# A change to a kernel

A Trainium2 kernel in raw Bass. Each change is traced through the code before it is run; then its result is given, and at the end why.

## The inputs

From the reference program:

~~~python
kernel_name = 'mk_adj_preln_d2_adj_r2_67c38e'
_drawn_inputs = setup_inputs
def setup_inputs(seed: int=0):
    np.random.seed(seed)
    _w = jnp.asarray
    def _rec_inputs():
        import jax
        import jax.numpy as jnp
        _gk = jax.random.key(seed)
        x = -0.006082 + 1.001 * jax.random.normal(jax.random.fold_in(_gk, 1), (8192, 64), jnp.float32)
        _w = (1.0 + jnp.arange(8192, dtype=jnp.float32)) ** (-0.5)
        _w = _w / _w.mean()
        _pij = jnp.clip(0.000244141 * _w[:, None] * _w[None, :], 0.0, 1.0)
        _a = jax.random.uniform(jax.random.fold_in(_gk, 2), (8192, 8192)) < _pij
        adj = _a.astype(jnp.int32)
        return (x, adj)
    x, adj = _rec_inputs()
    def _L0_gnn_setup():
        import jax, jax.numpy as jnp
        import numpy as np
        ALPHA = 0.2
        NEG_INF = -9000000000000000.0
        key = jax.random.key(seed)
        k1, k2, k3, k4 = jax.random.split(key, 4)
        N, F_IN, F_OUT = (512, 64, 64)
        h = jax.random.normal(k1, (N, F_IN), dtype=jnp.float32)
        adj = jax.random.randint(k2, (N, N), 0, 2, dtype=jnp.int32)
        lim_W = 1.414 * np.sqrt(6.0 / (F_IN + F_OUT))
        W = jax.random.uniform(k3, (F_IN, F_OUT), minval=-lim_W, maxval=lim_W, dtype=jnp.float32)
        lim_a = 1.414 * np.sqrt(6.0 / (2 * F_OUT + 1))
        a = jax.random.uniform(k4, (2 * F_OUT, 1), minval=-lim_a, maxval=lim_a, dtype=jnp.float32)
        return {'h': h, 'adj': adj, 'W': W, 'a': a}
    _L0_gnn_all = _L0_gnn_setup()
    _L0_gnn_in = {k: v for k, v in _L0_gnn_all.items() if k in ('W', 'a')}
    del _L0_gnn_all
    def _L1_gnn_setup():
        import jax, jax.numpy as jnp
        import numpy as np
        ALPHA = 0.2
        MASK_VAL = -9000000000000000.0
        key = jax.random.key(seed)
        k1, k2, k3 = jax.random.split(key, 3)
        N, D = (4096, 64)
        h = jax.random.normal(k1, (N, D), dtype=jnp.float32)
        adj = jax.random.randint(k2, (N, N), 0, 2, dtype=jnp.int32)
        a = jax.random.normal(k3, (2 * D, 1), dtype=jnp.float32) * (1.414 / np.sqrt(D))
        return {'h': h, 'adj': adj, 'a': a}
    _L1_gnn_all = _L1_gnn_setup()
    _L1_gnn_in = {k: v for k, v in _L1_gnn_all.items() if k in ('a',)}
    del _L1_gnn_all
    return {'x': x, 'adj': adj, 'L0_gnn_W': _L0_gnn_in['W'], 'L0_gnn_a': _L0_gnn_in['a'], 'L1_gnn_a': _L1_gnn_in['a']}
def setup_inputs(seed=0):
    import zlib
    import numpy as np
    out = dict(_drawn_inputs(seed))
    spreads = {}
    factors = {}
    for name, (base, spread) in spreads.items():
        noise = np.random.default_rng([zlib.crc32(name.encode()), seed]).standard_normal(out[name].shape)
        drawn = base * np.exp(spread * noise) if base else spread * noise
        out[name] = jnp.asarray(drawn.astype(out[name].dtype))
    for name, factor in factors.items():
        out[name] = (out[name] * factor).astype(out[name].dtype)
    return out
~~~

## The kernel

This version passes the check below. Parts that the changes do not touch are left out, as marked.

~~~python
import concourse.bass as bass
from concourse import mybir
from contextlib import ExitStack
F32 = mybir.dt.float32
F16 = mybir.dt.float16
I32 = mybir.dt.int32
U32 = mybir.dt.uint32
I16 = mybir.dt.int16
ALU = mybir.AluOpType
ACT = mybir.ActivationFunctionType
AX = mybir.AxisListType
P = 128
ALPHA = 0.2
# ... lines 14 to 16 left out
BITS = 16
# ... lines 18 to 20 left out
SEG = 4
RING = 4
HEAD_UNITS = [
# ... lines 24 to 27 left out
HEAD = len(HEAD_UNITS)
LEVELS0, LEVELS_HEAD, LEVELS_TAIL = 5, 4, 3
def units_of(t):
    return HEAD_UNITS[t] if t < HEAD else TAIL_UNITS
# ... lines 32 to 34 left out
    return sum(c for _, c in units_of(t))
# ... lines 36 to 39 left out
    for u, (_, c) in enumerate(units_of(t)):
# ... lines 41 to 45 left out
    return sum(r for r, _ in (units_of(t)[:-1] if t == 0 else units_of(t)))
# ... lines 47 to 56 left out
        self.static, self.t = t, i * RING + t
        self.par, self.ring = t % 2, t % RING
        self.pair = i * (RING // 2) + t // 2
        self.units, self.chunks, self.groups = units_of(t), chunks_of(t), groups_of(t)
        self.segments, self.levels = segments_of(t), levels_of(t)
# ... lines 62 to 64 left out
        self.segment = so_far(lambda k: len(segments_of(k)))
        self.group = so_far(groups_of)
        self.group_static = sum(groups_of(k) for k in range(t))
        self.ring_chunks = so_far(chunks_of, range(t % RING, t, RING), 1)
# ... lines 69 to 72 left out
class Window:
    def __init__(self, s, i, tiles):
        self.s, self.i, self.tiles = s, i, tiles
    def back(self, k):
        return Tile(self.s - k, self.i) if 0 <= self.s - k < self.tiles else None
def each_step(eng, tiles, lag, step, start=0):
    first = -(-(HEAD + lag) // RING) * RING
    for s in range(start, first):
        step(Window(s, 0, tiles))
    with eng.Fori(0, (tiles - first) // RING) as i:
        for s in range(first, first + RING):
            step(Window(s, i, tiles))
    for s in range(tiles, tiles + lag):
        step(Window(s, 0, tiles))
def gat_kernel(nc, x_d, adj_d, w_d, a0_d, a1_d, out_d):
    N, D = x_d.shape
    NT = N // P
# ... lines 90 to 100 left out
    R = D + 2
    RG = D + 1
    SZ = NT * D
    PIECES = 4
# ... lines 105 to 109 left out
    with ctx:
        def sb(name, shape, dt=F32):
            return ctx.enter_context(nc.sbuf_tensor(name, shape, dt))
# ... lines 113 to 116 left out
        def by_tile(ap, width=D):
            return ap.rearrange("p (t d) -> p t d", d=width)
# ... lines 119 to 121 left out
        table3 = by_tile(table[:, :], R)
# ... lines 123 to 125 left out
        agg3 = by_tile(agg[:, :])
        big_scores = agg[:, SZ - C0 * P:SZ]
        identity = sb("identity", [P, P])
        weights = sb("weights", [P, BITS * P], F16)
        before = sb("before", [P, P])
        halves, quarters = (sb(n, [P, len(HEAD_UNITS[0])]) for n in ("halves", "quarters"))
# ... lines 132 to 138 stand in the diff
        kept = sb("kept", [P, WORDS])
        found = sb("found", [P, 8 * word_rounds_of(0)])
# ... lines 141 to 161 left out
        index_all = sb("index_all", [P, NCH], U32)
        fault = sb("fault", [P, 4])
# ... lines 164 to 170 stand in the diff
        scores = [sb(f"scores{r}", [P, chunks_in(r, 1) * P]) for r in range(RING)]
        top = sb("top", [P, 8])
        shift = [sb(f"shift{b}", [P, 1]) for b in range(2)]
        den = sb("den", [P, RING])
        no_edge = sb("no_edge", [P, 2])
        rec = sb("rec", [P, 2])
        acc = sb("acc", [P, RING * D])
        acc3 = by_tile(acc[:, :])
        probsT = [sb(f"probsT{b}", [P, 512]) for b in range(2)]
        s1 = [sb(f"s1_{n}", [P, NT]) for n in range(2)]
        s1_slope = [sb(f"s1_slope{n}", [P, NT]) for n in range(2)]
# ... lines 182 to 188 left out
        h_sum = sb("h_sum", [P, 2 * D])
# ... lines 190 to 199 left out
        s2_row = adj[1][:, :].bitcast(F32)
        dense_scores = adj[0][:, :].bitcast(F32)
# ... lines 202 to 210 stand in the diff
        adj_in = [sem(f"adj_in{b}") for b in range(2)]
        casts, packs, counted = sem("signs_made"), sem("halves_packed"), sem("edges_counted")
        summed, placed, edged = sem("starts_summed"), sem("places_made"), sem("edges_packed")
        indexed, firsts = sem("indices_made"), sem("firsts_copied")
        dve_t, dve_i, dve_f = sem("dve_take_step"), sem("dve_index_step"), sem("dve_fault_step")
        fault_made, fault_sum, flag_made = sem("fault_made"), sem("fault_summed"), sem("flag_made")
        gates = sem("gate")
# ... lines 218 to 222 left out
        h_mean, h_total, s1_made, out_pairs, out_in = (sem("h_mean_summed"), sem("h_mean_made"), sem("s1_slope_made"),
                                                       sem("out_pairs_made"), sem("out_stored"))
        pool_m = sem("reach_made")
        class Table:
            def __init__(self, n):
                def s(name):
                    return sem(f"{name}_t{n}")
                self.n, self.layer = n, {0: 0, 2: 0, 3: 1}[n]
                self.step, self.act, self.var, self.root, self.h = (
# ... lines 232 to 238 stand in the diff
                    self.signals.append(sem(f"{name}_{n}"))
# ... lines 240 to 246 stand in the diff
                    s("masked"), s("dve_score_step"), s("shifted"), s("probs_made"))
                self.turned, self.turned_copied, self.group_summed = (
                    s("turned"), s("turned_copied"), s("group_summed"))
                self.copied = s("sums_copied")
        class Dense:
            def __init__(self, n, spare=None):
                def s(name):
                    return spare.signals.pop() if spare else sem(f"dense_{name}_{n}")
# ... lines 255 to 259 left out
        first_table, dense_tables = Table(0), [Table(2), Table(3)]
        layers = [Attention(0), Attention(1)]
        dense_layers = [Dense(0, layers[1]), Dense(1)]
        block = ctx.enter_context(nc.Block())
        class Steps:
# ... lines 265 to 267 left out
            def inc(self, ins):
                self.n += 1
                ins.then_inc(self.s, 1)
# ... lines 271 to 279 left out
        def gate(eng):
            eng.sem_inc(gates, 1)
# ... lines 282 to 300 left out
        def _(sp):
# ... lines 302 to 317 left out
            def dense_loads(L, B):
                sp.wait_ge(B.rows, NT // 4)
                with nc.allow_non_contiguous_dma(reason="one column, on the dense path alone"):
                    rows_dma(sp, True, s2_d[L.n], table3[:, :, D:D + 1], L.s2)
                sp.wait_ge(L.s2, 32)
                sp.dma_start(s2_row, s2_d[L.n].rearrange("n one -> one n").to_broadcast((P, N))
                             ).then_inc(L.s2, 16)
# ... lines 325 to 328 left out
                with sp.Fori(0, TAIL) as i:
                    sp.wait_ge(L.done, i + HEAD)
# ... lines 331 to 338 left out
            def step(w):
                load_tile(w)
                if w.s == 2:
                    sp.wait_ge(first_table.rows, NT // 4)
# ... lines 343 to 347 left out
            with sp.If(dense < 1):
# ... lines 349 to 359 left out
                sp.wait_ge(out_in, NT // RING * 16)
# ... lines 361 to 376 left out
        def _(pool):
            G = nc.gpsimd
            def make_consts():
                G.memset(identity[:, :], 0.0).then_inc(consts, 1)
                G.memset(before[:, :], 1.0).then_inc(consts, 1)
                pool.wait_ge(consts, 2)
                G.affine_select(out=identity[:, :], in_=identity[:, :], compare_op=ALU.not_equal, fill=1.0,
                                base=0, pattern=[[-1, P]], channel_multiplier=1).then_inc(consts, 1)
                G.affine_select(out=before[:, :], in_=before[:, :], compare_op=ALU.is_gt, fill=0.0,
                                base=0, pattern=[[1, P]], channel_multiplier=-1).then_inc(consts, 1)
                G.iota(word_no[:, :], [[1, WORDS]], base=-OFFSET, channel_multiplier=0,
# ... lines 388 to 395 stand in the diff
                    pool.wait_ge(L.group_summed, cur.groups_until(RING))
                G.tensor_copy(index[cur.ring][:, 0:cur.chunks], col(index_all, cur.chunk, cur.chunks)
                              ).then_inc(L.index_copied, 1)
                pool.wait_ge(L.index_copied, cur.t + 1)
                gate(pool)
                for c in range(cur.chunks):
                    G.indirect_dma_start(
# ... lines 403 to 408 stand in the diff
                count, first, half, mid, far = (
                    col(a, cur.unit, n) for a in (count_all, first_all, half_count, middle, reach))
                pool.wait_ge(firsts, cur.t + 1)
                gate(pool)
                c(G.tensor_tensor(half, count, halves[:, 0:n], ALU.mult))
                c.inc(G.tensor_tensor(far, half, quarters[:, 0:n], ALU.subtract))
                c(G.tensor_tensor(mid, halves[:, 0:n], half, ALU.subtract))
                c.inc(G.tensor_tensor(mid, mid, first, ALU.subtract))
            def sums(a):
# ... lines 418 to 420 left out
                pool.wait_ge(layers[0].copied, a.t + 2)
# ... lines 422 to 426 left out
                G.tensor_tensor(by_tile(pair_a[:, :]), acc3[:, r:r + 2, :],
                                rec[:, :].unsqueeze(2).to_broadcast(wide), ALU.mult).then_inc(pool_1, 1)
# ... lines 429 to 434 left out
                G.tensor_scalar(pair_b[:, :], pair_a[:, :], 0.0, None, ALU.min).then_inc(neg_made, 1)
# ... lines 436 to 444 left out
            def normal(a):
# ... lines 446 to 448 left out
                mean, var = (aggr[a.ring // 2][:, :].rearrange("p (t v) -> p t v", v=2)[:, :, k] for k in range(2))
# ... lines 450 to 458 left out
                c(G.tensor_scalar(z, z, -0.5, 1.5, ALU.mult, ALU.add))
                c(G.tensor_tensor(z, z, root, ALU.mult))
                c(G.tensor_tensor(by_tile(pair_h[:, :]), by_tile(pair_h[:, :]),
                                  z.unsqueeze(2).to_broadcast(wide), ALU.mult))
                c(G.tensor_scalar(pair_h[:, :], pair_h[:, :], 0.0, None, ALU.max))
                G.tensor_copy(table3[:, bass.ds(a.t, 2), 0:D], by_tile(pair_h[:, :])).then_inc(h_made, 1)
                c(G.tensor_tensor(h_sum[:, :], h_sum[:, :], pair_h[:, :], ALU.add))
# ... lines 466 to 475 stand in the diff
                    sums(w.back(7))
                if w.s % 2 == 0 and w.back(12):
                    normal(w.back(12))
# ... lines 479 to 484 stand in the diff
            pool.wait_ge(flag_made, 1)
            dense = pool.value_load(flag[0:1, 0:1], min_val=0, max_val=1)
            with pool.If(dense < 1):
                pool.wait_ge(pair_out, NT // 2 * 16)
                each_step(pool, NT, RING, step2)
        @block.scalar
        def _(act):
            A = nc.scalar
            def roots(B, k, n):
                at = slice(k * (NT // n), (k + 1) * (NT // n))
                act.wait_ge(B.var, k + 1)
                A.activation(stat[:, NT:2 * NT][:, at], stat[:, 0:NT][:, at], ACT.Ln, bias=eps[:, :]
                             ).then_inc(B.act, 1)
                act.wait_ge(B.act, k + 1)
                A.activation(stat[:, 2 * NT:3 * NT][:, at], stat[:, NT:2 * NT][:, at], ACT.Exp, scale=-0.5
                             ).then_inc(B.root, 1)
            def turn_weights(B):
                act.wait_ge(B.wT_ps, 1)
                A.copy(wT[:, :], sum_ps[0:D, 0:D]).then_inc(B.wT, 1)
                act.wait_ge(B.wa_ps, 1)
                A.copy(w_sb[:, D:R], sum_ps[0:D, 64:66]).then_inc(B.wa, 1)
            def make_table(B, quads):
                for q in quads:
                    act.wait_ge(B.hT_ps, q + 1)
                    if q >= 2:
                        act.wait_ge(B.rows_ps, q - 1)
                    A.copy(hT[q % 2][:, :], hT_ps[q % 2][0:D, :]).then_inc(B.hT, 1)
                    act.wait_ge(B.rows_ps, q + 1)
                    four = slice(4 * q, 4 * q + 4)
                    if B.layer == 0:
                        A.copy(table3[:, four, :], by_tile(rows_ps[q % 2][:, 0:4 * R], R)).then_inc(B.rows, 1)
                    else:
                        A.copy(table3[:, four, D:R], by_tile(rows_ps[q % 2][:, 0:8], 2)).then_inc(B.rows, 1)
            def mean(B):
                act.wait_ge(B.mean_ps, 1)
                A.copy(mean_row[B.layer][:, :], sum_ps[:, 0:D]).then_inc(B.mean, 1)
            def cast(cur, h):
                if h == 0:
                    act.wait_ge(adj_in[cur.par], cur.pair * 16 + 16)
                    if cur.static >= 2:
                        act.wait_ge(counted, cur.t - 1)
                if cur.static >= 1:
                    act.wait_ge(packs, cur.t * 2 - 1 + h)
                gate(act)
                A.activation(signs[h][:, :], adj[cur.par][:, h * HALF:(h + 1) * HALF], ACT.Sign,
                             accum_out=degree[cur.par][:, h:h + 1]).then_inc(casts, 1)
            def probs(L, t):
                act.wait_ge(L.shifted, t.t + 1)
                if t.static >= RING:
                    if L.n == 0:
                        act.wait_ge(recs, t.pair * 3 - 3)
                    else:
                        act.wait_ge(out_pairs, t.pair - 1)
                gate(act)
# ... lines 539 to 548 stand in the diff
                if t.static or k:
                    act.wait_ge(L.masked, g)
                act.wait_ge(L.s2_spread, g + 1)
                gate(act)
                A.activation(slope[:, 0:w], s2_ps[:, 0:w], ACT.Identity, bias=col(s1_slope[L.n], t.t),
                             scale=ALPHA).then_inc(L.slope_made, 1)
                A.activation(mask[:, 0:w], edge_no[:, KMAX + e0:KMAX + e0 + w], ACT.Abs,
                             bias=col(middle, t.unit + u)).then_inc(L.distance_made, 1)
            def copy_turned(L, t, k):
                chunks, buffer = place_of_group(t, k)
                n = len(chunks) * P
                act.wait_ge(L.turned, t.group + (k + 1))
                if t.group_static + k >= 2:
                    act.wait_ge(L.group_summed, t.group + k - 1)
# ... lines 563 to 588 stand in the diff
                    A.activation(pair_b[:, :], pair_b[:, :], ACT.Exp).then_inc(exp_made, 1)
                if w.s % 2 == 0 and w.back(12):
                    a = w.back(12)
                    root = root2[a.ring // 2][:, :]
# ... lines 593 to 595 left out
                    gate(act)
                    A.activation(root, aggr[a.ring // 2][:, :].rearrange("p (t v) -> p t v", v=2)[:, :, 1],
                                 ACT.Ln, bias=eps[:, :]).then_inc(act_r, 1)
                    act.wait_ge(act_r, a.pair + 1)
# ... lines 600 to 618 stand in the diff
                    gate(act)
                    A.activation(dense_scores, dense_scores, ACT.Exp, bias=shift[0][:, :],
                                 accum_out=den[:, 0:1]).then_inc(L.probs, 1)
# ... lines 622 to 641 stand in the diff
            with act.If(dense < 1):
                act.wait_ge(dots_made, NT // 2 * 4)
                A.mul(s1_slope[1][:, :], s1[1][:, :], ALPHA).then_inc(s1_made, 1)
# ... lines 645 to 651 stand in the diff
                    if L.n == 0:
                        turn_weights(B)
                    make_table(B, range(NT // 4))
                    mean(B)
                    dense_attend(L)
                    if L.n == 0:
                        act.wait_ge(L.neg, 1)
                        A.activation(exp_b, exp_b, ACT.Exp).then_inc(L.exp, 1)
        @block.vector
        def _(dve):
            V = nc.vector
            def make_consts():
                c = Steps(dve, dve_c)
                c.inc(V.memset(eps[:, :], EPS))
                c.inc(V.memset(mean_of[:, :], 1.0 / N))
                at = 0
                for t in range(HEAD):
                    for _, chunks in units_of(t):
                        c.inc(V.memset(room[:, at:at + 1], float(chunks * P)))
# ... lines 671 to 678 stand in the diff
                c.wait()
                return c.n
            def normalise(B, k, n, src3, centred3, square3, out3):
                at, m = slice(k * (NT // n), (k + 1) * (NT // n)), NT // n
                c = Steps(dve, B.step, 12 * k)
                var, _, y, z, mean = (stat[:, j * NT:(j + 1) * NT][:, at] for j in range(5))
# ... lines 685 to 691 left out
                V.tensor_scalar(var, var, 1.0 / D, None, ALU.mult).then_inc(B.var, 1)
# ... lines 693 to 703 left out
            def take(cur, between):
# ... lines 705 to 758 left out
                if cur.static >= 2:
                    dve.wait_ge(edged, cur.unit - len(units_of(cur.static - 1)))
# ... lines 761 to 773 left out
                V.scalar_tensor_tensor(out=col(missed, cur.t), in0=d[:, 0:1], scalar=d[:, 1:2],
                                       in1=found_n, op0=ALU.add, op1=ALU.subtract).then_inc(counted, 1)
                assert c.n == take_steps(cur.static), (cur.static, c.n, take_steps(cur.static))
            def index_of(t):
                dve.wait_ge(edged, t.unit + len(t.units))
                if t.static:
                    dve.wait_ge(indexed, t.t)
# ... lines 781 to 799 left out
            def score(L, cur):
                sc = scores_of(cur)
                for k, (u, c0, e0, n) in enumerate(cur.segments):
# ... lines 803 to 809 left out
                    V.tensor_scalar(mask[:, 0:w], mask[:, 0:w], col(reach, cur.unit + u), MASKED,
                                    ALU.is_gt, ALU.mult).then_inc(L.dve, 1)
                    yield
                    if k == 0 and cur.static >= RING:
                        dve.wait_ge(L.turned, cur.groups_until(RING))
# ... lines 815 to 826 left out
                if len(cur.segments) > 1:
                    m = top[:, 7:8]
                    V.tensor_reduce(m, top[:, 0:len(cur.segments)], AX.X, ALU.max).then_inc(L.dve, 1)
                    yield
                    dve.wait_ge(L.dve, cur.score_step + score_steps(cur.static))
                if cur.static >= 2:
                    dve.wait_ge(L.probs, cur.t - 1)
                V.tensor_scalar(shift[cur.par][:, :], m, -1.0, None, ALU.mult).then_inc(L.shifted, 1)
                yield
            def copy_sum(L, t):
                dve.wait_ge(L.group_summed, t.group + t.groups)
                if L.n == 0 and t.static >= RING:
                    dve.wait_ge(neg_made, t.pair - 1)
                V.tensor_copy(acc3[:, t.ring:t.ring + 1, :], sum_ps[:, 0:D].unsqueeze(1)
                              ).then_inc(L.copied, 1)
            def reciprocals(L, a, s, base):
                d = den[:, a.ring:a.ring + 2]
                dve.wait_ge(L.probs, a.t + 2)
# ... lines 845 to 847 left out
                V.tensor_tensor(rec[:, :], d, no_edge[:, :], ALU.add).then_inc(s, 1)
# ... lines 849 to 852 left out
            def variance(a):
# ... lines 854 to 864 left out
                V.bn_aggr(aggr[a.ring // 2][:, 0:2], stats[:, 0:6]).then_inc(dve_v, 1)
                V.bn_aggr(aggr[a.ring // 2][:, 2:4], stats[:, 6:12]).then_inc(var_made, 1)
# ... lines 867 to 880 left out
            def others(w):
                L = layers[0]
                if w.back(3):
                    if w.s == 3:
                        dve.wait_ge(s1_made, 2)
# ... lines 886 to 895 left out
                if w.s % 2 and w.back(13):
# ... lines 897 to 903 stand in the diff
                for _ in pieces:
# ... lines 905 to 924 left out
            def finish(a):
                wide = (P, 2, D)
                c = Steps(dve, out_step, a.pair * 6)
                for _ in reciprocals(layers[1], a, out_step, a.pair * 6):
                    pass
                c.n = 3
                c.wait()
                c.inc(V.tensor_tensor(by_tile(pair_a[:, :]), acc3[:, a.ring:a.ring + 2, :],
                                      rec[:, :].unsqueeze(2).to_broadcast(wide), ALU.mult))
                c(V.tensor_tensor(by_tile(pair_b[:, :]), no_edge[:, :].unsqueeze(2).to_broadcast(wide),
                                  mean_row[1][:, :].unsqueeze(1).to_broadcast(wide), ALU.mult))
                c(V.tensor_tensor(pair_a[:, :], pair_a[:, :], pair_b[:, :], ALU.add))
                x = tiles_of(x3, a.t, 2)
                V.scalar_tensor_tensor(out=x, in0=by_tile(pair_a[:, :]), scalar=0.0, in1=x, op0=ALU.max,
                                       op1=ALU.add).then_inc(out_pairs, 1)
# ... lines 940 to 953 stand in the diff
                per_tile = 1 + 3 * (N // BLK) + 1 + 2
                with dve.Fori(0, NT) as i:
                    c = Steps(dve, L.dve, i * per_tile)
                    dve.wait_ge(L.adj, i * 16 + 16)
                    c(V.tensor_scalar(dense_scores, adj[0][:, :], 0.0, MASKED, ALU.is_le, ALU.mult))
# ... lines 959 to 972 left out
                    for q in range(NT // 4):
                        dve.wait_ge(L.turned, i * (NT // 4) + (q + 1))
                        V.tensor_copy(probsT[0][:, :], turned_ps[:, :]).then_inc(L.copied, 1)
                    dve.wait_ge(L.summed, i + 1)
# ... lines 977 to 993 left out
            for k in range(PIECES):
                normalise(first_table, k, PIECES, x3, agg3, table3[:, :, 0:D], agg3)
            each_step(dve, NT, 13, step)
            judge()
# ... lines 998 to 1008 stand in the diff
                    dense_divide(L, c)
# ... lines 1010 to 1020 left out
                    else:
                        dve.wait_ge(L.x_in, 16)
                        V.scalar_tensor_tensor(out=agg[:, :], in0=agg[:, :], scalar=0.0, in1=x_b,
                                               op0=ALU.max, op1=ALU.add).then_inc(L.x_out, 1)
        @block.tensor
        def _(pe):
            T = nc.tensor
            def turn_weights(B):
                T.transpose(sum_ps[0:D, 0:D], w_sb[:, 0:D], identity[0:D, 0:D]).then_inc(B.wT_ps, 1)
# ... lines 1030 to 1033 left out
            def make_table(B, quads, pieces):
                rhs, n = (w_sb[:, :], R) if B.layer == 0 else (a_sb[:, 2:4], 2)
                for q in quads:
                    pe.wait_ge(B.h, q * pieces // (NT // 4) + 1)
                    if q >= 2:
                        pe.wait_ge(B.hT, q - 1)
                    for k in range(4):
                        t = 4 * q + k
                        h = agg3[:, t, :] if B.layer == 0 else table3[:, t, 0:D]
                        last = T.transpose(hT_ps[q % 2][0:D, k * P:(k + 1) * P], h, identity[:, :])
                    last.then_inc(B.hT_ps, 1)
                    pe.wait_ge(B.hT, q + 1)
                    if q >= 2:
                        pe.wait_ge(B.rows, q - 1)
                    for k in range(4):
                        last = T.matmul(rows_ps[q % 2][:, n * k:n * k + n], hT[q % 2][:, k * P:(k + 1) * P],
# ... lines 1050 to 1060 stand in the diff
                    pe.wait_ge(counted, cur.t - 1)
                for b in range(BITS // 2):
                    bit = h * (BITS // 2) + b
                    last = T.matmul(packed[cur.par][:, :], weights[:, bit * P:(bit + 1) * P],
                                    signs[h][:, b * WORDS:(b + 1) * WORDS], start=(bit == 0),
                                    stop=(bit == BITS - 1))
                last.then_inc(packs, 1)
            def starts(t):
                pe.wait_ge(counted, t.t + 1)
                nu = len(t.units)
                T.matmul(starts_ps[:, 0:nu], before[:, :], col(count_all, t.unit, nu), start=True,
                         stop=True).then_inc(summed, 1)
            def pack_edges(t):
                slot, chunk = 0, 0
                for u, (r, chunks) in enumerate(t.units):
                    pe.wait_ge(placed, t.unit + (u + 1))
                    for c in range(chunks):
                        at = 2 * (chunk + c)
                        for k in range(8 * r):
                            src = 8 * r - k + c * P
                            last = T.matmul(edges_ps[:, at:at + 2], place[:, src:src + P],
                                            values[t.par][:, 2 * (slot + k):2 * (slot + k) + 2],
                                            start=(k == 0), stop=(k == 8 * r - 1))
# ... lines 1084 to 1106 stand in the diff
                if t.static or k:
                    pe.wait_ge(L.turned_copied, t.group + k)
                chunks, _ = place_of_group(t, k)
                sc = scores_of(t)
                for c in chunks:
                    last = T.transpose(turned_ps[:, (c % 4) * P:(c % 4 + 1) * P],
                                       sc[:, c * P:(c + 1) * P], identity[:, :])
                last.then_inc(L.turned, 1)
            def sum_rows(L, t):
                for k in range(t.groups):
                    if k:
                        turn_probs(L, t, k)
                    chunks, buffer = place_of_group(t, k)
                    pe.wait_ge(L.turned_copied, t.group + (k + 1))
                    if k == 0 and t.static:
                        pe.wait_ge(L.copied, t.t)
                    for c in chunks:
                        last = T.matmul(sum_ps[:, 0:D], buffer[:, (c % 4) * P:(c % 4 + 1) * P],
                                        rows[t.ring][:, c * RG:c * RG + D], start=(c == 0),
# ... lines 1126 to 1166 stand in the diff
                return sc[:, HEAD * P:N].rearrange("p (k t) -> p t k", t=TAIL)[:, c - HEAD, :]
            def dense_attend(L):
                with pe.Fori(0, NT) as i:
                    pe.wait_ge(L.probs, i + 1)
                    for q in range(NT // 4):
                        for k in range(4):
                            last = T.transpose(turned_ps[:, k * P:(k + 1) * P],
                                               chunk_of(dense_scores, 4 * q + k), identity[:, :])
                        last.then_inc(L.turned, 1)
                        pe.wait_ge(L.copied, i * (NT // 4) + (q + 1))
                        for k in range(4):
                            c = 4 * q + k
                            last = T.matmul(sum_ps[:, 0:D], probsT[0][:, k * P:(k + 1) * P],
                                            table3[:, c, 0:D], start=(c == 0), stop=(c == NT - 1))
                    last.then_inc(L.summed, 1)
            B = first_table
# ... lines 1183 to 1196 stand in the diff
                     ).then_inc(fault_sum, 1)
            pe.wait_ge(flag_made, 1)
            dense = pe.value_load(flag[0:1, 0:1], min_val=0, max_val=1)
            with pe.If(dense < 1):
                pe.wait_ge(pool_3, NT // 2 * 9)
                for k in range(2):
                    last = T.matmul(sum_ps[:, 0:D], mean_of[:, :], h_sum[:, k * D:(k + 1) * D],
# ... lines 1204 to 1210 stand in the diff
                        pe.wait_ge(B.h, 1)
                        turn_weights(B)
                    make_table(B, range(NT // 4), 1)
                    mean(B)
                    pe.wait_ge(B.mean, 1)
# ... lines 1216 to 1228 left out
~~~

## The check

Each version is built for the chip and then run in the instruction-level simulator with its race detector on. The run must end, and the outputs must be finite and agree with the reference within bounds. A version can fail by a data race, a semaphore race, a deadlock, NaN or inf, wrong values, a read of memory that it has not written, or a refusal by the build. The simulator fills memory that was never written with NaN and refuses most reads of bytes that still belong to an earlier tile.

## Change 1, to the kernel above

~~~diff
--- before.py
+++ after.py
@@ -132,7 +132,7 @@
         mean_of = sb("mean_of", [P, P])
         word_no = sb("word_no", [P, WORDS])
         edge_no = sb("edge_no", [P, KMAX + EMAX], I16)
-        select = sb("select", [SEG, SEG * P])
+        ones = sb("ones", [P, P])
         room = sb("room", [P, NU])
         eps = sb("eps", [P, 1])
         keys = sb("keys", [P, WORDS])
@@ -164,7 +164,7 @@
         flag = sb("flag", [1, 1], I32)
         index = [sb(f"index{r}", [P, chunks_in(r, 0)], U32) for r in range(RING)]
         rows = [sb(f"rows{r}", [P, chunks_in(r, 0) * RG]) for r in range(RING)]
-        s2T = sb("s2T", [SEG, P])
+        diagonal = sb("diagonal", [P, SEG * P])
         slope = sb("slope", [P, SEG * P])
         mask = sb("mask", [P, SEG * P])
         leaky = sb("leaky", [P, SEG * P])
@@ -202,9 +202,9 @@
         def ps(name, shape):
             return ctx.enter_context(nc.psum_tensor(name, shape, F32))
         packed = [ps(f"packed{b}", [P, WORDS]) for b in range(2)]
-        starts_ps, edges_ps, s2T_ps = ps("starts_ps", [P, 512]), ps("edges_ps", [P, 512]), ps("s2T_ps", [P, 512])
+        starts_ps, edges_ps, spare_ps = ps("starts_ps", [P, 512]), ps("edges_ps", [P, 512]), ps("spare_ps", [P, 512])
         s2_ps, turned_ps, sum_ps = ps("s2_ps", [P, 512]), ps("turned_ps", [P, 512]), ps("sum_ps", [P, 512])
-        hT_ps = [turned_ps, s2T_ps]
+        hT_ps = [turned_ps, spare_ps]
         rows_ps = [s2_ps, edges_ps]
         consts, dve_c = sem("consts_made"), sem("dve_const_step")
         x_in, w_in, x_again = sem("x_in"), sem("w_in"), sem("x_again")
@@ -232,7 +232,7 @@
                     s("dve_step"), s("act_step"), s("var_made"), s("root_made"), s("h_made"))
                 self.wT_ps, self.wT, self.wa_ps, self.wa = s("wT_ps"), s("wT"), s("wa_ps"), s("wa")
                 self.hT_ps, self.hT, self.rows_ps, self.rows = s("hT_ps"), s("hT"), s("rows_ps"), s("rows")
-                self.mean_ps, self.mean, self.stored = s("mean_ps"), s("mean"), s("stored")
+                self.summed, self.mean_ps, self.mean, self.stored = s("summed"), s("mean_ps"), s("mean"), s("stored")
         class Attention:
             def __init__(self, n):
                 def s(name):
@@ -240,7 +240,7 @@
                     return self.signals[-1]
                 self.n, self.signals = n, []
                 self.index_copied, self.rows_in = s("index_copied"), [s(f"rows_in{r}") for r in range(RING)]
-                self.s2T_turned, self.s2T_made, self.s2_spread = s("s2T_turned"), s("s2T_made"), s("s2_spread")
+                self.diagonal_made, self.s2_spread = s("diagonal_made"), s("s2_spread")
                 self.slope_made, self.distance_made, self.s2_read = (
                     s("slope_made"), s("distance_made"), s("s2_read"))
                 self.masked, self.dve, self.shifted, self.probs = (
@@ -388,8 +388,8 @@
                        allow_small_or_imprecise_dtypes=True).then_inc(consts, 1)
                 G.iota(edge_no[:, :], [[1, KMAX + EMAX]], base=-KMAX, channel_multiplier=0,
                        allow_small_or_imprecise_dtypes=True).then_inc(consts, 1)
-                G.memset(h_sum[:, :], 0.0).then_inc(consts, 1)
                 G.memset(halves[:, :], 0.5).then_inc(consts, 1)
+                G.memset(ones[:, :], 1.0).then_inc(consts, 1)
                 G.memset(quarters[:, :], 0.25).then_inc(consts, 1)
             def gather(L, cur):
                 if cur.static >= RING:
@@ -403,6 +403,17 @@
                         rows[cur.ring][:, c * RG:(c + 1) * RG], None, table_d[L.n],
                         bass.IndirectOffsetOnAxis(ap=index[cur.ring][:, c:c + 1], axis=0)
                     ).then_inc(L.rows_in[cur.ring], 16)
+            def diagonals(L, t):
+                pool.wait_ge(L.rows_in[t.ring], (t.ring_chunks + t.chunks) * 16)
+                gate(pool)
+                for k, (u, c0, e0, n) in enumerate(t.segments):
+                    if t.static or k:
+                        pool.wait_ge(L.s2_spread, t.segment + k)
+                        gate(pool)
+                    s2 = by_tile(rows[t.ring][:, c0 * RG:(c0 + n) * RG], RG)[:, :, D:D + 1]
+                    G.tensor_tensor(by_tile(diagonal[:, 0:n * P], P), s2.to_broadcast((P, n, P)),
+                                    identity[:, :].unsqueeze(1).to_broadcast((P, n, P)), ALU.mult
+                                    ).then_inc(L.diagonal_made, 1)
             def reach_of(cur):
                 n = len(cur.units)
                 c = Steps(pool, pool_m, cur.t * 4, gated=True)
@@ -466,10 +477,15 @@
             def step(w):
                 if w.back(1):
                     reach_of(w.back(1))
-                cur = w.back(2)
-                if cur:
-                    pool.wait_ge(indexed, cur.t + 1)
-                    gather(layers[0], cur)
+                if w.back(3):
+                    diagonals(layers[0], w.back(3))
+                if w.back(2):
+                    pool.wait_ge(indexed, w.back(2).t + 1)
+                    gather(layers[0], w.back(2))
+                if w.s == RING:
+                    pool.wait_ge(first_table.mean, 1)
+                    G.memset(h_sum[:, :], 0.0).then_inc(consts, 1)
+                    pool.wait_ge(consts, 10)
                 if w.s % 2 and w.back(9):
                     residual(w.back(9))
                 if w.s % 2 and w.back(7):
@@ -479,6 +495,8 @@
             def step2(w):
                 if w.back(0):
                     gather(layers[1], w.back(0))
+                if w.back(1):
+                    diagonals(layers[1], w.back(1))
             make_consts()
             pool.wait_ge(first_table.stored, 32)
             each_step(pool, NT, 13, step)
@@ -539,10 +557,6 @@
                 sc = scores_of(t)
                 A.activation(sc, sc, ACT.Exp, bias=shift[t.par][:, :],
                              accum_out=den[:, t.ring:t.ring + 1]).then_inc(L.probs, 1)
-            def copy_s2(L, t, k):
-                n = t.segments[k][3]
-                act.wait_ge(L.s2T_turned, t.segment + (k + 1))
-                A.copy(s2T[0:n, :], s2T_ps[0:n, 0:P]).then_inc(L.s2T_made, 1)
             def slopes(L, t, k):
                 u, c0, e0, n = t.segments[k]
                 g, w = t.segment + k, n * P
@@ -563,26 +577,34 @@
                 gate(act)
                 A.copy(buffer[:, 0:n], turned_ps[:, 0:n]).then_inc(L.turned_copied, 1)
             def step(w):
-                L = layers[0]
+                L, B = layers[0], first_table
                 cur, t3, t5 = w.back(0), w.back(3), w.back(5)
-                if cur and w.s:
+                if cur:
                     cast(cur, 0)
+                if t5:
+                    probs(L, t5)
+                if cur:
                     cast(cur, 1)
                 if t3:
                     act.wait_ge(pool_m, t3.t * 4 + 4)
                     gate(act)
-                    copy_s2(L, t3, 0)
                     slopes(L, t3, 0)
                 if t5:
-                    probs(L, t5)
                     copy_turned(L, t5, 0)
                 if t3:
                     for k in range(1, len(t3.segments)):
-                        copy_s2(L, t3, k)
                         slopes(L, t3, k)
                 if t5:
                     for k in range(1, t5.groups):
                         copy_turned(L, t5, k)
+                if w.s < 2:
+                    make_table(B, range(w.s * NT // 8, (w.s + 1) * NT // 8))
+                if w.s == 1:
+                    A.mul(s1_slope[0][:, :], table3[:, :, D + 1], ALPHA).then_inc(s1_made, 1)
+                    A.copy(s1[0][:, :], table3[:, :, D + 1]).then_inc(s1_made, 1)
+                    act.wait_ge(s1_made, 2)
+                if w.s == 3:
+                    mean(B)
                 if w.s % 2 and w.back(9):
                     a = w.back(9)
                     act.wait_ge(neg_made, a.pair + 1)
@@ -600,19 +622,19 @@
                     A.activation(root, root, ACT.Exp, scale=-0.5).then_inc(root_made, 1)
             def step2(w):
                 L = layers[1]
-                cur, t1 = w.back(0), w.back(1)
-                if cur:
-                    copy_s2(L, cur, 0)
+                t1, t2 = w.back(1), w.back(2)
+                if t2:
+                    probs(L, t2)
                 if t1:
-                    probs(L, t1)
-                if cur:
-                    slopes(L, cur, 0)
-                    for k in range(1, len(cur.segments)):
-                        copy_s2(L, cur, k)
-                        slopes(L, cur, k)
+                    slopes(L, t1, 0)
+                if t2:
+                    copy_turned(L, t2, 0)
                 if t1:
-                    for k in range(t1.groups):
-                        copy_turned(L, t1, k)
+                    for k in range(1, len(t1.segments)):
+                        slopes(L, t1, k)
+                if t2:
+                    for k in range(1, t2.groups):
+                        copy_turned(L, t2, k)
             def dense_attend(L):
                 with act.Fori(0, NT) as i:
                     act.wait_ge(L.shifted, i + 1)
@@ -622,20 +644,9 @@
             act.preload_act_table_set("natural_log_exp_and_others")
             B = first_table
             act.wait_ge(dve_c, 1)
-            for k in range(PIECES // 2):
+            for k in range(PIECES):
                 roots(B, k, PIECES)
             turn_weights(B)
-            make_table(B, range(0, NT // 8))
-            first = Window(0, 0, NT).back(0)
-            cast(first, 0)
-            cast(first, 1)
-            for k in range(PIECES // 2, PIECES):
-                roots(B, k, PIECES)
-            make_table(B, range(NT // 8, NT // 4))
-            mean(B)
-            A.mul(s1_slope[0][:, :], table3[:, :, D + 1], ALPHA).then_inc(s1_made, 1)
-            A.copy(s1[0][:, :], table3[:, :, D + 1]).then_inc(s1_made, 1)
-            act.wait_ge(s1_made, 2)
             each_step(act, NT, 13, step)
             act.wait_ge(flag_made, 1)
             dense = act.value_load(flag[0:1, 0:1], min_val=0, max_val=1)
@@ -645,7 +656,7 @@
                 act.wait_ge(h_mean, 1)
                 A.copy(mean_row[1][:, :], sum_ps[:, 0:D]).then_inc(h_total, 1)
                 act.wait_ge(s1_made, 3)
-                each_step(act, NT, 1, step2)
+                each_step(act, NT, 2, step2)
             with act.If(dense > 0):
                 for L, B in zip(dense_layers, dense_tables):
                     roots(B, 0, 1)
@@ -671,8 +682,6 @@
                         at += 1
                 c.inc(V.memset(room[:, at:NU], float(TAIL_UNITS[0][1] * P)))
                 dve.wait_ge(consts, 9)
-                c.inc(V.tensor_copy(select[:, :].rearrange("k (c p) -> k c p", p=P),
-                                    identity[0:SEG, 0:SEG].unsqueeze(2).to_broadcast((SEG, SEG, P))))
                 for b in range(BITS):
                     c.inc(V.tensor_scalar(weights[:, b * P:(b + 1) * P], identity[:, :], float(1 << b),
                                           None, ALU.mult))
@@ -897,7 +906,13 @@
                     yield from dot(w.back(13))
                 if w.back(5):
                     copy_sum(L, w.back(5))
+            def sum_columns(B):
+                dve.wait_ge(B.rows, NT // 4)
+                V.tensor_reduce(h_sum[:, 0:D], table3[:, :, 0:D].rearrange("p t d -> p d t"), AX.X,
+                                ALU.add).then_inc(B.summed, 1)
             def step(w):
+                if w.s == 2:
+                    sum_columns(first_table)
                 pieces = others(w)
                 if w.back(0):
                     take(w.back(0), pieces)
@@ -940,14 +955,14 @@
                 dve.wait_ge(out_pairs, a.pair + 1)
             def step2(w):
                 L = layers[1]
-                if w.back(0):
-                    for _ in score(L, w.back(0)):
+                if w.back(1):
+                    for _ in score(L, w.back(1)):
                         pass
-                if w.back(1):
-                    copy_sum(L, w.back(1))
-                if w.s % 2 == 0 and w.back(2):
-                    dve.wait_ge(L.copied, w.back(2).t + 2)
-                    finish(w.back(2))
+                if w.back(2):
+                    copy_sum(L, w.back(2))
+                if w.s % 2 and w.back(3):
+                    dve.wait_ge(L.copied, w.back(3).t + 2)
+                    finish(w.back(3))
             def dense_attend(L):
                 BLK = SEG * P
                 dve.wait_ge(L.s2, 48)
@@ -998,11 +1013,12 @@
             dense = dve.value_load(flag[0:1, 0:1], min_val=0, max_val=1)
             with dve.If(dense < 1):
                 dve.wait_ge(h_total, 1)
-                each_step(dve, NT, 2, step2)
+                each_step(dve, NT, 3, step2)
             with dve.If(dense > 0):
                 dve.wait_ge(x_again, 32)
                 normalise(dense_tables[0], 0, 1, x3, by_tile(centred_b), by_tile(square_b), agg3)
                 for L, B in zip(dense_layers, dense_tables):
+                    sum_columns(B)
                     dve.wait_ge(B.mean, 1)
                     dense_attend(L)
                     c = Steps(dve, L.post)
@@ -1050,11 +1066,9 @@
                                         rhs, start=True, stop=True)
                     last.then_inc(B.rows_ps, 1)
             def mean(B):
-                pe.wait_ge(B.rows, NT // 4)
-                for t in range(NT):
-                    last = T.matmul(sum_ps[:, 0:D], mean_of[:, :], table3[:, t, 0:D], start=(t == 0),
-                                    stop=(t == NT - 1))
-                last.then_inc(B.mean_ps, 1)
+                pe.wait_ge(B.summed, 1)
+                T.matmul(sum_ps[:, 0:D], mean_of[:, :], h_sum[:, 0:D], start=True, stop=True
+                         ).then_inc(B.mean_ps, 1)
             def words_of(cur, h):
                 pe.wait_ge(casts, cur.t * 2 + (h + 1))
                 if h == 0 and cur.static >= 2:
@@ -1084,23 +1098,13 @@
                     last.then_inc(edged, 1)
                     slot += 8 * r
                     chunk += chunks
-            def turn_s2(L, t, k):
-                u, c0, e0, n = t.segments[k]
-                if k == 0:
-                    pe.wait_ge(L.rows_in[t.ring], (t.ring_chunks + t.chunks) * 16)
-                if t.static or k:
-                    pe.wait_ge(L.s2T_made, t.segment + k)
-                s2 = by_tile(rows[t.ring][:, c0 * RG:(c0 + n) * RG], RG)[:, :, D]
-                T.transpose(s2T_ps[0:n, 0:P], s2, identity[:, :]).then_inc(L.s2T_turned, 1)
             def spread_s2(L, t, k):
                 n = t.segments[k][3]
-                pe.wait_ge(L.s2T_made, t.segment + (k + 1))
                 if t.static or k:
                     pe.wait_ge(L.s2_read, t.segment + k)
-                for c in range(n):
-                    last = T.matmul(s2_ps[:, c * P:(c + 1) * P], select[0:n, c * P:(c + 1) * P],
-                                    s2T[0:n, :], start=True, stop=True)
-                last.then_inc(L.s2_spread, 1)
+                pe.wait_ge(L.diagonal_made, t.segment + (k + 1))
+                T.matmul(s2_ps[:, 0:n * P], ones[:, :], diagonal[:, 0:n * P], start=True, stop=True
+                         ).then_inc(L.s2_spread, 1)
             def turn_probs(L, t, k):
                 if k == 0:
                     pe.wait_ge(L.probs, t.t + 1)
@@ -1126,41 +1130,41 @@
                                         stop=(c == t.chunks - 1))
                     last.then_inc(L.group_summed, 1)
             def step(w):
-                L = layers[0]
+                L, B = layers[0], first_table
                 cur, t1, t3, t5 = (w.back(k) for k in (0, 1, 3, 5))
-                if cur and w.s:
+                if cur:
                     words_of(cur, 0)
                 if t1:
                     starts(t1)
-                if cur and w.s:
-                    words_of(cur, 1)
                 if t3:
-                    turn_s2(L, t3, 0)
                     spread_s2(L, t3, 0)
                 if t5:
                     turn_probs(L, t5, 0)
+                if cur:
+                    words_of(cur, 1)
                 if t1:
                     pack_edges(t1)
                 if t3:
                     for k in range(1, len(t3.segments)):
-                        turn_s2(L, t3, k)
                         spread_s2(L, t3, k)
                 if t5:
                     sum_rows(L, t5)
+                if w.s < 2:
+                    make_table(B, range(w.s * NT // 8, (w.s + 1) * NT // 8), PIECES)
+                if w.s == 3:
+                    mean(B)
             def step2(w):
                 L = layers[1]
-                cur, t1 = w.back(0), w.back(1)
-                if cur:
-                    turn_s2(L, cur, 0)
-                    spread_s2(L, cur, 0)
+                t1, t2 = w.back(1), w.back(2)
                 if t1:
-                    turn_probs(L, t1, 0)
-                if cur:
-                    for k in range(1, len(cur.segments)):
-                        turn_s2(L, cur, k)
-                        spread_s2(L, cur, k)
+                    spread_s2(L, t1, 0)
+                if t2:
+                    turn_probs(L, t2, 0)
                 if t1:
-                    sum_rows(L, t1)
+                    for k in range(1, len(t1.segments)):
+                        spread_s2(L, t1, k)
+                if t2:
+                    sum_rows(L, t2)
             def chunk_of(sc, c):
                 if c < HEAD:
                     return sc[:, c * P:(c + 1) * P]
@@ -1183,14 +1187,7 @@
             pe.wait_ge(consts, 9)
             pe.wait_ge(w_in, 6 * 16)
             turn_weights(B)
-            make_table(B, range(0, NT // 8), PIECES)
-            first = Window(0, 0, NT).back(0)
-            pe.wait_ge(dve_c, 3 + sum(len(units_of(t)) for t in range(HEAD)) + 1 + BITS)
-            words_of(first, 0)
-            words_of(first, 1)
-            make_table(B, range(NT // 8, NT // 4), PIECES)
-            mean(B)
-            pe.wait_ge(B.mean, 1)
+            pe.wait_ge(dve_c, 2 + sum(len(units_of(t)) for t in range(HEAD)) + 1 + BITS)
             each_step(pe, NT, 5, step)
             pe.wait_ge(fault_made, 1)
             T.matmul(edges_ps[0:1, 256:257], fault[:, 2:3], fault[:, 3:4], start=True, stop=True
@@ -1204,7 +1201,7 @@
                                     start=(k == 0), stop=(k == 1))
                 last.then_inc(h_mean, 1)
                 pe.wait_ge(h_total, 1)
-                each_step(pe, NT, 1, step2)
+                each_step(pe, NT, 2, step2)
             with pe.If(dense > 0):
                 for L, B in zip(dense_layers, dense_tables):
                     if L.n == 0:
~~~

### Trace

1. Hunks in order.
   - SBUF: `select` becomes `ones` [128,128]; `s2T` becomes `diagonal` [128,512].
   - PSUM: `s2T_ps` is renamed `spare_ps`. `hT_ps = [turned_ps, spare_ps]` and `rows_ps = [s2_ps, edges_ps]` stay.
   - Semaphores: `summed` is added per table. `s2T_turned` and `s2T_made` give way to `diagonal_made`.
   - Pool: the `h_sum` memset leaves `make_consts`, and a memset of `ones` enters. `diagonals` is new. At `w.s == RING`, `h_sum` is zeroed after `first_table.mean`. `step2` gains `diagonals`.
   - ACT: `copy_s2` goes and `probs(t5)` moves between the casts. `make_table` enters steps 0 and 1, and `mean` enters step 3. `step2` is one step later.
   - DVE: the `select` constant goes. `sum_columns` runs at step 2, and `step2` moves by one.
   - PE: `mean` becomes one matmul and `turn_s2` goes. `spread_s2` is one matmul. `make_table` enters steps 0 and 1 after `pack_edges` and `sum_rows`. The preamble wait drops by one.

2. Constants. Does `consts` still reach 9 before its readers? Two memsets, two affine_selects, two iotas, then `halves`, `ones`, `quarters` give 9. The tenth increment follows `pool.wait_ge(first_table.mean, 1)`. That cannot be met until PE has passed `pe.wait_ge(consts, 9)`, so waits for 9 are met by the first nine alone. For `dve_c`, one removed `c.inc` matches the change from 3 to 2. Closed.

3. `h_sum`. DVE writes columns 0:64 at step 2 and increments `B.summed`. PE waits `B.summed` 1 and reads. ACT waits `mean_ps`, copies, and increments `mean`. Pool waits `mean` 1 and zeroes all 128 columns, then waits `consts` 10 before any accumulation, the first of which is `normal(w.back(12))`. Each of these pairs is ordered. `mean_of` holds 1/N, so ones-weighted partition sums of the column sums give the mean. Closed for these pairs.

4. `diagonal` and `ones`. Segment k holds diag(s2) per chunk. `ones.T @ diagonal` gives `out[m, c*128+p] = s2[p, c]`, the spread that `select` gave. The width is n*128 ≤ 512 fp32, one bank. Pool reads only SBUF (`rows`, `identity`). Reuse of the single buffer is held by `pool.wait_ge(L.s2_spread, t.segment + k)`. The write of `s2_ps` waits `s2_read`. The rows are in, by `rows_in` at `(t.ring_chunks + t.chunks) * 16`. `gather` reuses `rows` only after `group_summed`, which comes through `probs` and so after the spread. Legal and ordered.

5. Start-up order: can Pool's `first_table.stored` wait close a cycle? `stored` needs `rows` at 16 (NT = 64, NT//4 = 16). ACT and PE reach 16 at the end of their step 1. ACT steps 0 and 1 wait on `adj_in`, `packs`, `hT_ps` and `rows_ps`. PE steps 0 and 1 wait on `casts`, `counted`, `placed`, `B.h`, `B.hT` and `B.rows`. Pool's printed outputs, `pool_m` and the gathers, are first used with `w.back(3)`. DVE's lines for `placed` are left out. If they belong to DVE step 1, matching PE's `pack_edges(t1)`, no cycle appears.

6. `s2_ps` and `turned_ps` as table banks. `make_table` ends at PE step 1. `spread_s2` first runs at step 3 for tile 0, and its data needs the gather, which needs the stored table and so `rows` 16. `turn_probs` starts at step 5. These two banks are safe, and `spare_ps` has no other user.

7. `edges_ps` as `rows_ps[1]`. In the old order all sixteen quads came before `each_step`, so no `pack_edges` had run. Now PE step 1, with `t1` = tile 0, runs:
   - `words_of(1, 0)`, `starts(0)`, `words_of(1, 1)`;
   - `pack_edges(0)`, writing `edges_ps[:, at:at+2]` from column 0 and incrementing `edged`;
   - `make_table(B, range(8, 16), PIECES)`.
   
   Quad 9 writes `rows_ps[1][:, n*k:n*k+n]` with n = R = 66. That is columns 0 to 263 of `edges_ps`, over tile 0's edge pairs.

8. Is anything between the two a wait for tile 0's edges to be consumed? Quad 8 waits `B.h` ≥ 8*4//16+1 = 3 and `B.hT` ≥ 7, then `B.hT` ≥ 9 and `B.rows` ≥ 7. Quad 9 waits `B.h` 3, `B.hT` 8, `B.hT` 10 and `B.rows` 8. `B.h` was filled by DVE's four `normalise` calls before its `each_step`. `hT` and `rows` come from ACT, whose step 1 waits `adj_in`, `packs` 1 and `packs` 2, then table signals. None depends on `indexed`.

9. Who reads the edges? `index_of(t)` on DVE waits `edged, t.unit + len(t.units)` and increments `indexed`; its reading lines are left out. For tile 0 it can begin only after `pack_edges(0)` completes, the very point where PE moves on to the table. DVE is a separate engine with its own stream, and the Trainium skill's overview says engines synchronize only through semaphores. PE needs nothing from DVE from `edged` to quad 9's matmuls. The read of tile 0's edges therefore has no order before the overwrite.

10. Could DVE's position help? If `index_of(0)` runs in DVE step 1, it races with PE's quads 9, 11, 13 and 15 and with ACT's reads of the bank; the PSUM page makes simultaneous access to one bank and quadrant by two engines an error. If it runs in DVE step 2, `sum_columns` stands in front with `dve.wait_ge(B.rows, NT // 4)`. The read is then ordered after the overwrite, and tile 0's indices are made from table rows: wrong neighbours, or offsets outside the table in the indirect DMA. The call site is left out, so the form is open, but neither placement protects the edges.

11. Remaining places. In `step` on PE and ACT the new order is `cast(cur,0)`, `probs(t5)`, `cast(cur,1)` against `words_of(cur,0)`, `spread_s2(t3,0)`, `turn_probs(t5,0)`, `words_of(cur,1)`. `spread_s2` waits on `s2_read`, whose last increment for the earlier tile precedes this step. No cycle is seen. In `step2` the lags are PE and ACT 2, DVE 3. `finish(w.back(3))` at odd `w.s` gets even tiles, with `copied` ≥ t+2 met at that step. `sum_columns(B)` on the dense path precedes the `B.mean` wait. The `step2` lags and `finish` close.

12. Weighing. Reuse of `edges_ps` by quads 9 to 15 during PE step 1 is present on every schedule, with no wait protecting tile 0's edges. The printed lines show a PE write with no order after DVE's read, so the leading forecast is a data race on that bank. Overwritten indices, giving wrong values or an out-of-range gather, are the alternative if the hidden call sits in step 2.

Verdict before the run: it fails with a data race (chance of passing: 13 in 100).

### Result

The version failed with a data race.

~~~text
PsumBankConflict: PSUM bank conflict (core 0): PE WRITE(edges_ps) and the earlier DVE READ(edges_ps) both use PSUM bank 3, partitions 0-31, and nothing orders them: the earlier instruction is DVE instruction #158 and engine PE is only synchronized with DVE instructions through #156.
Prior Instruction I-4813 : DVE TensorReduce wait:S[edges_packed]>=5 out=[dt.float32@edge_f_set:[[24, 128], [1, 24]]] in=[dt.float32@edges_ps_set:[[512, 128], [2, 24], [1, 2]]] op=AluOpType.add axis=AxisListType.X  update:S[dve_index_step]++1
Current Instruction I-10015 :  PE Matmult wait:S[rows_t0]>=8 out=[dt.float32@edges_ps_set:[[512, 128], [1, 66]]] in=[dt.float32@w_sb_set:[[66, 64], [1, 66]], dt.float32@probsT1_set:[[512, 64], [1, 128]]] start_tensor_calc=True stop_tensor_calc=True tile_size=(64, 128) tile_position=(0, 0) 
~~~

## Trying a fix

Steps 7 to 9 found this: the PE WRITE is quad 9, waiting rows_t0 at 8 with a 66-column output; the DVE READ, #158, follows edges_packed at 5, while PE is synchronized only through #156. `rows_ps[1]` needs a bank idle during steps 0 and 1: `sum_ps`.

~~~diff
--- before.py
+++ after.py
@@ -206,5 +206,5 @@
         s2_ps, turned_ps, sum_ps = ps("s2_ps", [P, 512]), ps("turned_ps", [P, 512]), ps("sum_ps", [P, 512])
         hT_ps = [turned_ps, spare_ps]
-        rows_ps = [s2_ps, edges_ps]
+        rows_ps = [s2_ps, sum_ps]
         consts, dve_c = sem("consts_made"), sem("dve_const_step")
         x_in, w_in, x_again = sem("x_in"), sem("w_in"), sem("x_again")
~~~

The table leaves `edges_ps`. In `sum_ps`, quad 1 waits `B.hT` 2, which ACT signals after its weight copies. PE's `mean` waits `summed`, which DVE signals after `rows` 16. Tile 0's sums wait `turned_copied`, after ACT's mean copy. Dense tables start after earlier sums are read. No bank or count is added. Left-out aliases, or a second fault behind the first, are the remaining risk. Chance of passing: 81 in 100.

The patched version failed with a data race.

~~~text
RaceCondition: Single-core race (core 0)
READ(table) without proper synchronization with prior op WRITE(table) which is Activation instruction #46, but this READ is only synchronized with Activation instructions through #45.
Prior Instruction I-2905 : ACT TensorCopy wait:S[rows_ps_t0]>=16 out=[dt.float32@table_set+3960:[[4224, 128], [1, 264]]] in=[dt.float32@sum_ps_set:[[512, 128], [1, 264]]]  update:S[rows_t0]++1
Current Instruction I-2906 : ACT Activation out=[dt.float32@s1_slope0_set:[[64, 128], [1, 64]]] in=[dt.float32@table_set+65:[[4224, 128], [66, 64]], 0, 0.2, 0] func=ActivationFunctionType.Identity  update:S[s1_slope_made]++1
~~~

### A second try, on top of the first

The first fault is gone: the run passed quad 9, and a fault it hid now shows. The prior instruction, ACT #46, waits rows_ps_t0 at 16 and writes the last quad of `table`, adding the last of 16 to rows_t0. The current one is `A.mul(s1_slope[0]...)`: it reads column 65 of all 64 rows of `table` and carries no wait, so ACT is synchronized only through #45. Change 1 set this off. It moved `mean(B)`, whose `act.wait_ge(B.mean_ps, 1)` had stood between the copies and this read, from before the two `s1` lines to step 3. Program order on one engine does not finish a write before the next read. The repair can supply a wait for `B.rows` at NT // 4 = 16 in front of both reads. Moving `mean` back would undo the new order. The other printed readers of the table already wait for `rows` or `stored`.

~~~diff
--- before.py
+++ after.py
@@ -601,4 +601,5 @@
                     make_table(B, range(w.s * NT // 8, (w.s + 1) * NT // 8))
                 if w.s == 1:
+                    act.wait_ge(B.rows, NT // 4)
                     A.mul(s1_slope[0][:, :], table3[:, :, D + 1], ALPHA).then_inc(s1_made, 1)
                     A.copy(s1[0][:, :], table3[:, :, D + 1]).then_inc(s1_made, 1)
~~~

ACT alone adds sixteen to `rows_t0`, all issued before this wait, so it is met when copy #46 lands and cannot deadlock. It covers the `A.mul` and the `A.copy` behind it. Step 3's `mean` has its own wait, and Pool's read of `identity` follows DVE's wait for nine `consts`. The later steps and the second layer have not run yet, so a further hidden race is the main risk. Chance of passing: 80 in 100.

The patched version passed the check.

The run confirms both hunks together on the taken path; the patched version was not run on a chip. The patch cures both faults and keeps the whole change; the table's odd quads now share `sum_ps` with the sums. The second try's "The other printed readers of the table already wait for `rows` or `stored`" is false: in layer 1, PE's `make_table` reads `table3[:, t, 0:D]` after `B.h`. The first try's claim on dense tables rests on left-out lines.

## Why change 1 failed

The deciding rule is the one that step 9 names: engines are ordered only through semaphores. A bank and quadrant with two uses on different engines therefore needs a wait, direct or through a chain of waits, that puts the first writer of the later use after the last reader of the earlier one. Before the change, all sixteen quads of `make_table` stood ahead of `each_step`, so table rows had left `edges_ps` before any edges were packed.

A chip could be harmed, depending on timing. The Trainium skill's PSUM page says two engines on one bank and quadrant at once raise `PSUM_COLLISION`, with wrong read data. Without overlap, a late read would still find table rows (not run).

The second fault lies inside one engine: a read of what that engine has just written needs a wait for the write. The Trainium skill's Vector engine page measures stale reads there, a ScalarE accumulator output used as the next op's `scale` among them. Before the change the wait inside `mean(B)` gave that order by way of PE, whose own `mean` began with `pe.wait_ge(B.rows, NT // 4)`.

The trace in hindsight. The forecast was right. Steps 7 to 9 decided it: the bank, the quad, and DVE's read after `edged` with nothing holding PE. The run settles step 10's open placement: I-4813 is the earlier access, so the read is not behind `sum_columns`. Steps 5, 9 and 10 leaned on left-out DVE lines and said so. The trace missed the second fault, which the run after the first try showed: step 1 lists the moves of `make_table` and `mean`, but no step asks what the two `s1` lines on ACT then waited for. The patched version supplies that wait.

To carry over. When table building or other start-up work moves inside a pipelined loop, list every PSUM alias it writes and check that a wait covers the last reader of the loop's own data in that bank. Check also which waits left with the moved block, including one that ordered an engine's read of its own write.
